# A change to a kernel

A Trainium2 kernel in Tile for eight cores. Each change is traced through the code before it is run; then its result is given, and at the end why.

## The inputs

From the reference program:

~~~python
kernel_name = 'mk_decoder_postln_d1_seqx_r8_4dee4f'
~~~

The reference program's inputs, by name, type and shape, before any split over the cores:

~~~text
x: bfloat16 [16, 56, 128]
ctx_768: bfloat16 [16, 1500, 96]
L0_attn_in_proj_w: bfloat16 [128, 288]
L0_attn_conv_w: bfloat16 [4, 1, 288]
L0_attn_conv_b: bfloat16 [288]
L0_attn_theta: bfloat16 [1, 1, 32, 4, 4]
L0_attn_decay_slopes: bfloat16 [28]
L0_attn_anchor_slopes: bfloat16 [4]
L0_attn_score_scale: bfloat16 [32]
L0_attn_deriv_logits: bfloat16 [3]
L0_attn_norm_scale: bfloat16 [32]
L0_attn_W_re: bfloat16 [16, 4]
L0_attn_W_im: bfloat16 [16, 4]
L0_attn_out_proj_w: bfloat16 [128, 128]
L0_xattn_Wq: bfloat16 [128, 128]
L0_xattn_bq: bfloat16 [128]
L0_xattn_Wk: bfloat16 [96, 128]
L0_xattn_bk: bfloat16 [128]
L0_xattn_Wv: bfloat16 [96, 128]
L0_xattn_bv: bfloat16 [128]
L0_ffn_Wr: bfloat16 [8, 128]
L0_ffn_br: bfloat16 [8]
L0_ffn_W1: bfloat16 [8, 512, 128]
L0_ffn_b1: bfloat16 [8, 512]
L0_ffn_W2: bfloat16 [8, 128, 512]
L0_ffn_b2: bfloat16 [8, 128]
L0_ffn_gamma: bfloat16 [128]
L0_ffn_beta: bfloat16 [128]
~~~

## The kernel

This version passes the check below.

~~~python
import math
import concourse.bass as bass
import concourse.tile as tile
from concourse import mybir
ACT = mybir.ActivationFunctionType
OP = mybir.AluOpType
AX = mybir.AxisListType
F32 = mybir.dt.float32
F16 = mybir.dt.float16
BF = mybir.dt.bfloat16
E = mybir.EngineType
U32 = mybir.dt.uint32
I32 = mybir.dt.int32
SHARD = ("core_a", "core_b", "hbm")
MAGIC = 12582912.0
TWO_PI = 6.283185
T = 128
def input_shard_spec():
    return {
        "x": (SHARD, None, None),
        "ctx_768": (SHARD, None, None),
        "L0_ffn_W1": (SHARD, None, None),
        "L0_ffn_b1": (SHARD, None),
        "L0_ffn_W2": (SHARD, None, None),
    }
def bcast(ap, parts):
    return ap.unsqueeze(0).broadcast_to([parts] + list(ap.shape))
def kernel(tc: tile.TileContext, ins: dict, outs: list) -> None:
    nc = tc.nc
    V, S, G, PE, SY = nc.vector, nc.scalar, nc.gpsimd, nc.tensor, nc.sync
    ins = {k: v[tuple(slice(None) for _ in v.shape)] for k, v in ins.items()}
    A = {k[8:]: v for k, v in ins.items() if k.startswith("L0_attn_")}
    X = {k[9:]: v for k, v in ins.items() if k.startswith("L0_xattn_")}
    Fn = {k[7:]: v for k, v in ins.items() if k.startswith("L0_ffn_")}
    x_in, ctx_in, out = ins["x"], ins["ctx_768"], outs[0][:, :, :]
    groups = [list(range(8))]
    with (
        tc.tile_pool(name="sb", bufs=1) as sb,
        tc.tile_pool(name="ps", bufs=1, space=bass.MemoryType.PSUM) as ps,
        tc.manual_schedule(engines={E.PE, E.Activation, E.DVE, E.SP}),
    ):
        def st(shape, dt, name):
            return sb.tile(shape, dt, name=name)
        psum = ps.tile([128, 8, 512], F32, name="psum")
        def pt(bank, shape, dt=F32):
            v = psum[0:shape[0], bank]
            v = v.bitcast(BF) if dt == BF else v
            v = v[:, 0:math.prod(shape[1:])]
            if len(shape) == 3:
                v = v.rearrange("p (a b) -> p a b", a=shape[1])
            if len(shape) == 4:
                v = v.rearrange("p (a b c) -> p a b c", a=shape[1], b=shape[2])
            return v
        x_bf = st([56, 2, 128], BF, "x_bf")
        SY.dma_start(out=x_bf[:], in_=x_in.rearrange("b l d -> l b d"))
        cw = st([4, 288], BF, "cw")
        S.dma_start(out=cw[:], in_=A["conv_w"].rearrange("j o c -> j (o c)"))
        S.preload_act_table_set("natural_log_exp_and_others")
        w_in = st([128, 288], BF, "w_in")
        SY.dma_start(out=w_in[:], in_=A["in_proj_w"])
        sl = st([T, 32], BF, "sl")
        SY.dma_start(out=sl[:, 0:28], in_=bcast(A["decay_slopes"], T))
        SY.dma_start(out=sl[:, 28:32], in_=bcast(A["anchor_slopes"], T))
        ssc = st([T, 32], BF, "ssc")
        SY.dma_start(out=ssc[:], in_=bcast(A["score_scale"], T))
        dl = st([T, 3], BF, "dl")
        SY.dma_start(out=dl[:], in_=bcast(A["deriv_logits"], T))
        th = st([T, 512], BF, "th")
        SY.dma_start(out=th[:], in_=bcast(A["theta"].flatten(), T))
        wq = st([128, 128], BF, "wq")
        SY.dma_start(out=wq[:], in_=X["Wq"])
        wk = st([96, 128], BF, "wk")
        SY.dma_start(out=wk[:], in_=X["Wk"])
        wo = st([128, 128], BF, "wo")
        SY.dma_start(out=wo[:], in_=A["out_proj_w"])
        w1 = st([128, 4, 128], BF, "w1")
        SY.dma_start(out=w1[:], in_=Fn["W1"].rearrange("e (p c) d -> p (e c) d", c=4))
        b1 = st([128, 4], BF, "b1")
        SY.dma_start(out=b1[:], in_=Fn["b1"].rearrange("e (p c) -> p (e c)", c=4))
        ctr = st([125, 2, 12, 96], BF, "ctr")
        SY.dma_start(out=ctr[:].rearrange("p b c d -> p b (c d)"), in_=ctx_in.rearrange("b (p c) d -> p b (c d)", c=12))
        w2 = st([128, 512], BF, "w2")
        SY.dma_start(out=w2[:], in_=Fn["W2"].rearrange("e d f -> d (e f)"))
        bq = st([128, 1], BF, "bq")
        SY.dma_start(out=bq[:], in_=X["bq"].unsqueeze(1))
        wv = st([96, 128], BF, "wv")
        SY.dma_start(out=wv[:], in_=X["Wv"])
        bvb = st([T, 128], BF, "bvb")
        SY.dma_start(out=bvb[:], in_=bcast(X["bv"], T))
        wr = st([8, 128], BF, "wr")
        SY.dma_start(out=wr[:], in_=Fn["Wr"])
        br = st([T, 8], BF, "br")
        SY.dma_start(out=br[:], in_=bcast(Fn["br"], T))
        b2 = st([8, 128], BF, "b2")
        SY.dma_start(out=b2[:], in_=Fn["b2"])
        gam = st([T, 128], BF, "gam")
        SY.dma_start(out=gam[:], in_=bcast(Fn["gamma"], T))
        bet = st([T, 128], BF, "bet")
        SY.dma_start(out=bet[:], in_=bcast(Fn["beta"], T))
        pool_order = tc.manual_schedule(engines={E.Pool})
        pool_order.__enter__()
        wz = st([128, 128], BF, "wz")
        V.memset(wz[:], 0.0)
        p_warm = pt(7, [128, 128])
        def warm(n):
            for _ in range(n):
                PE.matmul(p_warm[:], wz[:], wz[:], start=True, stop=True)
        idb = st([128, 128], BF, "idb")
        V.memset(idb[:], 1.0)
        G.affine_select(out=idb[:], in_=idb[:], pattern=[[1, 128]], compare_op=OP.is_equal,
                        fill=0.0, base=0, channel_multiplier=-1)
        par = st([T, 1], I32, "par")
        G.iota(par[:], pattern=[[0, 1]], base=0, channel_multiplier=1)
        cb = st([1, 288], BF, "cb")
        G.dma_start(out=cb[:], in_=A["conv_b"].unsqueeze(0))
        wri = st([4, 2, 16], BF, "wri")
        for r, k in enumerate(("W_re", "W_im")):
            G.dma_start(out=wri[:, r], in_=A[k].rearrange("(h m) o -> h (m o)", h=4))
        nsb = st([4, 2, 4], BF, "nsb")
        G.dma_start(out=nsb[:], in_=A["norm_scale"].rearrange("(r h m) -> h r m", r=2, h=4))
        xT = st([128, 128], BF, "xT")
        V.memset(xT[:], 0.0)
        zx, zg, zs = st([128, 131], BF, "zx"), st([128, 131], BF, "zg"), st([32, 131], BF, "zs")
        for z in (zx, zg, zs):
            V.memset(z[:, 0:3], 0.0)
        ones = st([1, 128], BF, "ones")
        V.memset(ones[:], 1.0)
        epst = st([128, 1], F32, "epst")
        V.memset(epst[:], 1e-5)
        hpi = st([T, 1], F32, "hpi")
        V.memset(hpi[:], math.pi / 2)
        lnb = st([128, 1], F32, "lnb")
        V.memset(lnb[:], -10.0 * math.log(2.0))
        r2c = st([T, 128], BF, "r2c")
        tri = st([T, T], BF, "tri")
        V.memset(tri[:], 1.0)
        blk = st([128, 32, 4], BF, "blk")
        V.memset(blk[:], 1.0)
        pos0 = st([T, 1], I32, "pos0")
        V.tensor_scalar(pos0[:], par[:], 63, None, OP.bitwise_and)
        npos = st([T, 32], F32, "npos")
        V.tensor_scalar(npos[:, 0:28], pos0[:].broadcast_to([T, 28]), 55.0, -55.0, OP.min, OP.add)
        V.tensor_scalar(npos[:, 28:32], pos0[:].broadcast_to([T, 4]), 55.0, -1.0, OP.min, OP.mult)
        sel = st([4, 32, 4], BF, "sel")
        V.tensor_scalar(sel[:], idb[0:4, 0:4].unsqueeze(1).broadcast_to([4, 32, 4]), -1.0, None, OP.mult)
        cen = st([128, 128], BF, "cen")
        V.tensor_scalar(cen[:], idb[:], -1.0 / 128, None, OP.add)
        idf = st([128, 128], F32, "idf")
        V.tensor_copy(idf[:], idb[:])
        G.affine_select(out=tri[:], in_=tri[:], pattern=[[1, T]], compare_op=OP.is_ge,
                        fill=0.0, base=0, channel_multiplier=-1)
        G.memset(tri[0:64, 64:128], 0.0)
        cwT = st([128, 3, 4], F32, "cwT")
        dg = st([128, 4, 128], BF, "dg")
        wns4 = st([4, 8, 4], BF, "wns4")
        def pool_mid():
            G.tensor_tensor(dg[:], idb[:].unsqueeze(1).broadcast_to([128, 4, 128]), cwT[:, 1].unsqueeze(2).broadcast_to([128, 4, 128]), OP.mult)
            G.affine_select(out=blk[:], in_=blk[:], pattern=[[-4, 32], [0, 4]], compare_op=OP.is_ge,
                            fill=0.0, base=0, channel_multiplier=1)
            G.affine_select(out=blk[:], in_=blk[:], pattern=[[4, 32], [0, 4]], compare_op=OP.is_ge,
                            fill=0.0, base=3, channel_multiplier=-1)
            G.tensor_tensor(wns4[:], wri[:].rearrange("p r (m o) -> p (r m) o", o=4),
                            nsb[:].rearrange("p r m -> p (r m)").unsqueeze(2).broadcast_to([4, 8, 4]), OP.mult)
        p_wn = pt(4, [128, 32], F32)
        wns = st([128, 8, 4], BF, "wns")
        bd = st([128, 8, 32, 4], BF, "bd")
        wn_mm = lambda: PE.matmul(p_wn[:], sel[:].rearrange("p k h -> p (k h)"), wns4[:].rearrange("p r o -> p (r o)"), start=True, stop=True)
        wn_cp = lambda: V.tensor_copy(wns[:].rearrange("p r o -> p (r o)"), p_wn[:])
        def pool_bd(r):
            G.tensor_tensor(bd[:, 4 * r:4 * r + 4], blk[:].unsqueeze(1).broadcast_to([128, 4, 32, 4]),
                            wns[:, 4 * r:4 * r + 4].unsqueeze(2).broadcast_to([128, 4, 32, 4]), OP.mult)
        w1m = st([128, 4, 128], BF, "w1m")
        def make_w1m():
            G.tensor_tensor(w1m[:, :, 0:127], w1[:, :, 0:127], w1[:, :, 127:128].broadcast_to([128, 4, 127]), OP.subtract)
            G.tensor_copy(w1m[:, :, 127], b1[:])
        bqx = st([128, 128], BF, "bqx")
        iot = st([T, 8], F32, "iot")
        warm(6)
        p_xT = pt(0, [128, 2, 64], BF)
        for b in range(2):
            PE.transpose(p_xT[:, b, 0:56], x_bf[:, b], idb[0:56, 0:56])
        p_cw = pt(3, [128, 3, 4], BF)
        for n in (2, 0, 1):
            c = min(128, 288 - 128 * n)
            PE.transpose(p_cw[0:c, n], cw[:, 128 * n:128 * n + c], idb[0:4, 0:4])
        V.tensor_copy(xT[:].rearrange("d (b l) -> d b l", b=2)[:, :, 0:56], p_xT[:, :, 0:56])
        V.tensor_copy(cwT[0:32, 2], p_cw[0:32, 2])
        V.tensor_copy(cwT[:, 0:2], p_cw[:, 0:2])
        ds = st([32, 4, 32], BF, "ds")
        V.tensor_tensor(ds[:], idb[0:32, 0:32].unsqueeze(1).broadcast_to([32, 4, 32]), cwT[0:32, 2].unsqueeze(2).broadcast_to([32, 4, 32]), OP.mult)
        dx = st([128, 4, 128], BF, "dx")
        for j in range(4):
            V.tensor_scalar(dx[:, j], idb[:], cwT[:, 0, j:j + 1], None, OP.mult)
        pool_mid()
        xTv = xT[:]
        p_zs, p_zx, p_zg = pt(4, [32, T]), pt(0, [128, T]), pt(6, [128, T])
        PE.matmul(p_zs[:], w_in[:, 256:288], xTv, start=True, stop=True)
        PE.matmul(p_zx[:], w_in[:, 0:128], xTv, start=True, stop=True)
        PE.matmul(p_zg[:], w_in[:, 128:256], xTv, start=True, stop=True)
        S.copy(zs[:, 3:131], p_zs[:])
        S.copy(zx[:, 3:131], p_zx[:])
        na = st([T, 32], F32, "na")
        S.activation(na[:], sl[:], ACT.Abs)
        sp = st([T, 32], F32, "sp")
        V.scalar_tensor_tensor(sp[:], sl[:], 0.0, npos[:], OP.max, OP.mult)
        p_sr = pt(5, [T, 32], F32)
        p_x = pt(1, [T, 128], F32)
        p_g = pt(2, [128, T], F32)
        for j in range(4):
            PE.matmul(p_sr[:], zs[:, j:j + T], ds[:, j], start=j == 0, stop=False)
        PE.matmul(p_sr[:], ones[:], cb[:, 256:288], start=False, stop=True)
        PE.matmul(p_x[:], ones[:], cb[:, 0:128], start=True, stop=False)
        for j in range(4):
            PE.matmul(p_x[:], zx[:, j:j + T], dx[:, j], start=False, stop=j == 3)
        xv = p_x[:]
        warm(6)
        spe = st([T, 32], F32, "spe")
        S.activation(spe[:], na[:], ACT.Exp, scale=-1.0)
        spl = st([T, 32], F32, "spl")
        S.activation(spl[:], spe[:], ACT.Ln, bias=1.0)
        S.copy(zg[:, 3:131], p_zg[:])
        s1 = st([T, 32], F32, "s1")
        V.tensor_tensor(s1[:], p_sr[:], ssc[:], OP.mult)
        s2 = st([T, 32], F32, "s2")
        V.tensor_scalar(s2[:], s1[:], 20.0, -20.0, OP.min, OP.max)
        dmx = st([T, 1], F32, "dmx")
        V.tensor_reduce(dmx[:], dl[:], AX.X, OP.max, negate=True)
        dec = st([T, 32], F32, "dec")
        V.tensor_tensor(dec[:], spl[:], npos[:], OP.mult)
        s3 = st([T, 32], F32, "s3")
        V.tensor_tensor(s3[:], s2[:], sp[:], OP.add)
        arg = st([T, 32], F32, "arg")
        V.tensor_tensor(arg[:], dec[:], s3[:], OP.add)
        de = st([T, 3], F32, "de")
        dsum = st([T, 1], F32, "dsum")
        S.activation(de[:], dl[:], ACT.Exp, bias=dmx[:], accum_out=dsum[:])
        pwx = st([T, 32, 4], BF, "pwx")
        S.activation(pwx[:], arg[:].unsqueeze(2).broadcast_to([T, 32, 4]), ACT.Exp)
        S.preload_act_table_set("silu_and_others")
        ph = st([T, 4, 128], F32, "ph")
        rr = st([T, 4, 128], F32, "rr")
        uu = st([T, 4, 128], F16, "uu")
        ua = st([T, 4, 128], F16, "ua")
        sc = st([T, 2, 2, 2, 128], BF, "sc")
        rem = st([T, 2, 4, 128], BF, "rem")
        thv = th[:].rearrange("t (k m) -> t m k", m=4)
        hsl = [slice(0, 2), slice(2, 4)]
        i16 = mybir.dt.int16
        for hs in hsl:
            V.scalar_tensor_tensor(ph[:, hs], xv.unsqueeze(1).broadcast_to([T, 2, 128]), 1.0 / (2 * math.pi), thv[:, hs], OP.mult, OP.mult)
        for hs in hsl:
            V.tensor_scalar(rr[:, hs], ph[:, hs], MAGIC, MAGIC, OP.add, OP.subtract)
        pl = st([T, 128], F32, "pl")
        pl2 = st([T, 128], F32, "pl2")
        pp = st([T, 128], BF, "pp")
        V.tensor_tensor(uu[:, 0:2], ph[:, 0:2], rr[:, 0:2], OP.subtract)
        V.tensor_scalar(pl[:], xv, de[:, 2:3], de[:, 1:2], OP.mult, OP.subtract)
        V.tensor_scalar(ua[:, 0:2].bitcast(i16), uu[:, 0:2].bitcast(i16), 0x7FFF, None, OP.bitwise_and)
        V.tensor_tensor(uu[:, 2:4], ph[:, 2:4], rr[:, 2:4], OP.subtract)
        V.tensor_tensor(pl2[:], pl[:], xv, OP.mult)
        V.tensor_scalar(ua[:, 2:4].bitcast(i16), uu[:, 2:4].bitcast(i16), 0x7FFF, None, OP.bitwise_and)
        for h, hs in enumerate(hsl):
            S.activation(sc[:, h, 1], uu[:, hs], ACT.Sin, scale=TWO_PI)
            S.activation(sc[:, h, 0], ua[:, hs], ACT.Sin, scale=-TWO_PI, bias=hpi[:])
        scl = 1.0 / math.sqrt(128.0)
        p_den = pt(3, [128, T], F32)
        PE.matmul(p_den[:], pwx[:].rearrange("t k h -> t (k h)"), tri[:], start=True, stop=True)
        warm(3)
        for j in range(4):
            PE.matmul(p_g[:], dg[:, j], zg[:, j:j + T], start=j == 0, stop=False)
        PE.matmul(p_g[:], cb[:, 128:256], ones[:], start=False, stop=True)
        ctxT = st([96, 2, 12, 125], BF, "ctxT")
        def ctx_tr(i):
            p = pt((5, 6, 4)[i], [96, 2, 4, 128], BF)
            for b in range(2):
                for c in range(4):
                    PE.transpose(p[:, b, c, 0:125], ctr[:, b, 4 * i + c], idb[0:125, 0:125])
            return p
        p_w3 = pt(6, [128, 3, 128], F32)
        PE.matmul(p_w3[:, 0], wq[:], cen[:], start=True, stop=True)
        PE.matmul(p_w3[:, 1], wo[:], idb[:], start=True, stop=True)
        PE.matmul(p_w3[:, 2, 0:96], wk[:], idb[0:96, 0:96], start=True, stop=True)
        wn_mm()
        warm(11)
        wn_cp()
        V.scalar_tensor_tensor(pp[:], pl2[:], de[:, 0:1], pwx[:].rearrange("t k h -> t (k h)"), OP.subtract, OP.mult)
        pool_bd(0)
        pool_bd(1)
        G.tensor_copy(bqx[:], bq[:].broadcast_to([128, 128]))
        make_w1m()
        wrc = st([8, 128], F32, "wrc")
        wrm = st([8, 2], F32, "wrm")
        wrT = st([128, 8], F32, "wrT")
        G.iota(iot[:], pattern=[[1, 8]], base=0, channel_multiplier=0, allow_small_or_imprecise_dtypes=True)
        gt = st([128, T], F32, "gt")
        S.activation(gt[:], p_g[:], ACT.Silu)
        w3 = st([128, 3, 128], BF, "w3")
        wqT, woT, wkT = w3[:, 0], w3[:, 1], w3[:, 2, 0:96]
        S.copy(w3[:].rearrange("p a b -> p (a b)")[:, 0:352], p_w3[:].rearrange("p a b -> p (a b)")[:, 0:352])
        S.preload_act_table_set("natural_log_exp_and_others")
        for h in range(2):
            V.tensor_tensor(rem[:, h], sc[:, h].rearrange("t r m k -> t (r m) k"), pp[:].unsqueeze(1).broadcast_to([T, 4, 128]), OP.mult)
        dn = st([128, T], F32, "dn")
        V.tensor_scalar(dn[:], p_den[:], 1e-4, dsum[:], OP.max, OP.mult)
        dn3 = st([128, T], F32, "dn3")
        num = st([128, 2, 4, T], BF, "num")
        sq = st([128, 2, 4, T], BF, "sq")
        p_n = []
        for h in range(2):
            p = pt(h, [128, 4, T])
            for m in range(4):
                PE.matmul(p[:, m], rem[:, h, m], tri[:], start=True, stop=True)
            p_n.append(p)
        p_a = pt(4, [128, 96], F32)
        PE.matmul(p_a[:], wqT, wkT, start=True, stop=True)
        wa = st([128, 96], BF, "wa")
        p_t0 = ctx_tr(0)
        V.tensor_copy(num[:, 0], p_n[0][:])
        S.activation(sq[:, 1], p_n[1][:], ACT.Square)
        V.scalar_tensor_tensor(dn3[:], dn[:], 32e-5, dn[:], OP.mult, OP.mult)
        V.tensor_tensor(sq[:, 0], num[:, 0], num[:, 0], OP.mult)
        V.tensor_copy(num[:, 1], p_n[1][:])
        S.copy(wa[:], p_a[:])
        wrj = st([8, 128], F32, "wrj")
        S.activation(wrj[:], wr[:], ACT.Copy, accum_out=wrm[:, 0:1])
        G.tensor_scalar(wrm[:, 1:2], wrm[:, 0:1], -1.0 / 128, None, OP.mult)
        G.tensor_scalar(wrc[:], wr[:], wrm[:, 1:2], None, OP.add)
        pool_order.__exit__(None, None, None)
        warm(6)
        p_y = pt(2, [128, T], F32)
        p_ms = pt(3, [128, T], F32)
        blkf = blk[:].rearrange("p k o -> p (k o)")
        order = [(h, r, m) for h in range(2) for r in range(2) for m in range(2)]
        def y_mm(h):
            for n, (r, m) in enumerate([(0, 0), (0, 1), (1, 0), (1, 1)]):
                PE.matmul(p_y[:], bd[:, 4 * r + 2 * h + m].rearrange("p k o -> p (k o)"), num[:, h, 2 * r + m],
                          start=h == 0 and n == 0, stop=h == 1 and n == 3)
        PE.matmul(p_ms[:], idf[:], dn3[:], start=True, stop=False)
        for n in range(4):
            PE.matmul(p_ms[:], blkf, sq[:, 0, n], start=False, stop=False)
        for n in range(4):
            PE.matmul(p_ms[:], blkf, sq[:, 1, n], start=False, stop=n == 3)
        y_mm(0)
        y_mm(1)
        p_b = pt(4, [128, 2, 96], F32)
        PE.matmul(p_b[:, 0], woT, wa[:], start=True, stop=True)
        PE.matmul(p_b[:, 1], bqx[:], wkT, start=True, stop=True)
        wsh = st([128, 8, 128], BF, "wsh")
        wall = st([128, 8, 8, 128], BF, "wall")
        cwo = st([128, 2, 96], BF, "cwo")
        lv = st([128, T], F32, "lv")
        S.activation(lv[:], p_ms[:], ACT.Ln, scale=2.0 ** -25)
        gr = st([128, T], F32, "gr")
        S.activation(gr[:], lv[:], ACT.Exp, scale=-0.5, bias=lnb[:])
        S.copy(cwo[:], p_b[:])
        S.copy(ctxT[:, :, 0:4], p_t0[:, :, :, 0:125])
        yg0 = st([128, T], F32, "yg0")
        V.tensor_tensor(yg0[:], p_y[:], gt[:], OP.mult)
        yg = st([128, T], BF, "yg")
        V.tensor_tensor(yg[:], yg0[:], gr[:], OP.mult)
        p_o = pt(0, [T, 128], F32)
        PE.matmul(p_o[:], xTv, idb[:], start=True, stop=False)
        p_q = pt(1, [96, T], F32)
        PE.matmul(p_q[:], wa[:], xTv, start=True, stop=False)
        p_t1 = ctx_tr(1)
        PE.matmul(p_o[:], yg[:], wo[:], start=False, stop=True)
        PE.matmul(p_q[:], cwo[:, 0], yg[:], start=False, stop=False)
        p_t2 = ctx_tr(2)
        p_w = pt(5, [128, 8, 128], BF)
        for c in range(4):
            PE.transpose(p_w[:, c], w1m[:, c], idb[:])
            PE.transpose(p_w[:, 4 + c], w2[:, c::4], idb[:])
        cnt = [0]
        def stats(src, eps=epst[:]):
            i = cnt[0] = cnt[0] + 1
            bs = st([T, 6], F32, f"bs{i}")
            V.bn_stats(bs[:], src)
            mv = st([T, 2], F32, f"mv{i}")
            V.bn_aggr(mv[:], bs[:])
            l = st([T, 1], F32, f"ll{i}")
            S.activation(l[:], mv[:, 1:2], ACT.Ln, bias=eps)
            return mv, l
        def rstd(l):
            rs = st([T, 1], F32, f"rs{cnt[0]}")
            S.activation(rs[:], l[:], ACT.Exp, scale=-0.5)
            return rs
        mv1, l1 = stats(p_o[:])
        V.tensor_copy(ctxT[:, :, 4:8], p_t1[:, :, :, 0:125])
        sd1 = st([T, 1], F32, "sd1")
        S.activation(sd1[:], l1[:], ACT.Exp, scale=0.5)
        rs1 = rstd(l1)
        zc = st([T, 96], BF, "zc")
        V.tensor_scalar(zc[:], cwo[:, 1], sd1[:], None, OP.mult)
        PE.matmul(p_q[:], zc[:], idb[:], start=False, stop=True)
        p_wr = pt(6, [128, 8], F32)
        PE.transpose(p_wr[:], wrc[:], idf[0:8, 0:8])
        S.copy(ctxT[:, :, 8:12], p_t2[:, :, :, 0:125])
        qk = st([96, T], BF, "qk")
        V.tensor_scalar(qk[:], p_q[:], scl, None, OP.mult)
        V.tensor_copy(wrT[:], p_wr[:])
        S.copy(wsh[:], p_w[:])
        with tc.collective(replica_groups=groups, shared_outs=[wall[:]], sems=1) as cc:
            (recv,) = cc.sems
            inc = cc.remote_dma_broadcast_einops(wall[:].rearrange("p e c f -> p e (c f)"), wsh[:].rearrange("p c f -> p (c f)"),
                                                 remote_sem=recv, repeat="R p f -> S p R f")
            cc.wait_inc(recv, inc, acquire=[wall[:]])
        nm = st([T, 3], F32, "nm")
        nb = st([T, 3], F32, "nb")
        ssum = st([T, 3], F32, "ssum")
        ex = st([T, 12, 125], BF, "ex")
        exT = st([125, 12, T], BF, "exT")
        octT = st([96, 3, T], BF, "octT")
        x1 = st([T, 128], F32, "x1")
        x1v = st([T, 128], F32, "x1v")
        p_s = [pt(b, [T, 500]) for b in (2, 3, 1)]
        p_e = [pt(b, [125, 4, T], BF) for b in (4, 6, 5)]
        p_oc = [pt(b, [96, T]) for b in (2, 3, 0)]
        p_O = [pt(b, [T, 128]) for b in (1, 2, 3)]
        def scores(i):
            for b in range(2):
                PE.matmul(p_s[i][64 * b:64 * b + 64], qk[:, 64 * b:64 * b + 64], ctxT[:, b, 4 * i:4 * i + 4].rearrange("d c p -> d (c p)"),
                          start=True, stop=True)
        def smax(i):
            V.tensor_reduce(nm[:, i:i + 1], p_s[i], AX.X, OP.max, negate=True)
            if i == 0:
                V.tensor_tensor(nb[:, 0:1], nm[:, 0:1], rs1[:], OP.mult)
            else:
                V.scalar_tensor_tensor(nb[:, i:i + 1], nm[:, i:i + 1], rs1[:], nb[:, i - 1:i], OP.mult, OP.min)
        def sexp(i):
            S.activation(ex[:, 4 * i:4 * i + 4].rearrange("q c p -> q (c p)"), p_s[i], ACT.Exp, bias=nb[:, i:i + 1],
                         scale=rs1[:], accum_out=ssum[:, i:i + 1])
        def extr(i):
            for c in range(4):
                PE.transpose(p_e[i][:, c], ex[:, 4 * i + c], idb[:])
        def excp(i, ts=slice(0, T)):
            V.tensor_copy(exT[:, 4 * i:4 * i + 4, ts], p_e[i][:, :, ts])
        def pctx(i, bs=(0, 1)):
            for b in bs:
                for c in range(4):
                    PE.matmul(p_oc[i][:, 64 * b:64 * b + 64], ctr[:, b, 4 * i + c], exT[:, 4 * i + c, 64 * b:64 * b + 64], start=c == 0, stop=c == 3)
        def pv(i):
            PE.matmul(p_O[i], octT[:, i], wv[:], start=True, stop=True)
        V.tensor_scalar(x1[:], p_o[:], mv1[:, 0:1], rs1[:], OP.subtract, OP.mult)
        scores(0)
        scores(1)
        scores(2)
        warm(10)
        smax(0)
        sexp(0)
        smax(1)
        sexp(1)
        smax(2)
        sexp(2)
        ff = st([T, 2], F32, "ff")
        S.activation(ff[:], nb[:, 0:2], ACT.Exp, scale=-1.0, bias=nb[:, 2:3])
        extr(0)
        warm(6)
        excp(0)
        extr(1)
        warm(2)
        V.tensor_tensor(x1v[:], x1[:], bvb[:], OP.add)
        excp(1)
        pctx(0)
        extr(2)
        S.copy(octT[:, 0], p_oc[0])
        pctx(1)
        sa = st([T, 3], F32, "sa")
        V.scalar_tensor_tensor(sa[:, 0:1], ssum[:, 0:1], ff[:, 0:1], ssum[:, 2:3], OP.mult, OP.add)
        excp(2, slice(0, 64))
        V.scalar_tensor_tensor(sa[:, 1:2], ssum[:, 1:2], ff[:, 1:2], sa[:, 0:1], OP.mult, OP.add)
        excp(2, slice(64, T))
        S.copy(octT[:, 1], p_oc[1])
        pv(0)
        pctx(2, (0,))
        pctx(2, (1,))
        pv(1)
        o0 = st([T, 128], F32, "o0")
        S.activation(o0[:], p_O[0], ACT.Copy, scale=ff[:, 0:1])
        S.copy(octT[:, 2], p_oc[2])
        a0 = st([T, 128], F32, "a0")
        V.scalar_tensor_tensor(a0[:], x1v[:], sa[:, 1:2], o0[:], OP.mult, OP.add)
        a1 = st([T, 128], F32, "a1")
        V.scalar_tensor_tensor(a1[:], p_O[1], ff[:, 1:2], a0[:], OP.mult, OP.add)
        warm(3)
        pv(2)
        warm(9)
        r2 = st([T, 128], F32, "r2")
        V.tensor_tensor(r2[:], p_O[2], a1[:], OP.add)
        V.scalar_tensor_tensor(sa[:, 2:3], sa[:, 1:2], 1e-5, sa[:, 1:2], OP.mult, OP.mult)
        mv2, l2 = stats(r2[:], sa[:, 2:3])
        S.activation(r2c[:, 127:128], l2[:], ACT.Exp, scale=0.5)
        p_r2 = pt(4, [128, T], F32)
        PE.transpose(p_r2[:], r2[:], idf[:])
        warm(6)
        r2T = st([128, T], F32, "r2T")
        V.tensor_copy(r2T[:], p_r2[:])
        V.tensor_scalar(r2c[:, 0:127], r2[:, 0:127], mv2[:, 0:1], None, OP.subtract)
        rs2 = rstd(l2)
        p_lg = pt(6, [T, 8], F32)
        PE.matmul(p_lg[:], r2T[:], wrT[:], start=True, stop=True)
        p_x2b = pt(1, [128, T], BF)
        PE.transpose(p_x2b[:], r2c[:], idb[:])
        x2T = st([128, T], BF, "x2T")
        S.copy(x2T[:], p_x2b[:])
        warm(2)
        hT = st([128, 8, 4, T], BF, "hT")
        p_h = [None] * 8
        def first(e):
            p_h[e] = pt((0, 2, 3, 1)[e % 4], [128, 4, T])
            for c in range(4):
                PE.matmul(p_h[e][:, c], wall[:, e, c], x2T[:], start=True, stop=True)
        def relu(e, eng):
            if eng is S:
                S.activation(hT[:, e], p_h[e][:], ACT.Relu)
            else:
                V.tensor_scalar(hT[:, e], p_h[e][:], 0.0, None, OP.max)
        p_oe = [None] * 8
        def second(e):
            p_oe[e] = pt((5, 4, 6)[e % 3], [T, 128])
            for c in range(4):
                PE.matmul(p_oe[e][:], hT[:, e, c], wall[:, e, 4 + c], start=c == 0, stop=c == 3)
        x2 = st([T, 128], F32, "x2")
        xbt = st([T, 128], F32, "xbt")
        lg = st([T, 8], F32, "lg")
        V.scalar_tensor_tensor(lg[:], p_lg[:], rs2[:], br[:], OP.mult, OP.add)
        mx = st([T, 8], F32, "mx")
        V.max(mx[:], lg[:])
        nm1 = st([T, 1], F32, "nm1")
        V.tensor_scalar(nm1[:], mx[:, 0:1], -1.0, None, OP.mult)
        ix = st([T, 8], U32, "ix")
        V.max_index(ix[:], mx[:], lg[:])
        ew = st([T, 1], F32, "ew")
        S.activation(ew[:], mx[:, 1:2], ACT.Exp, bias=nm1[:])
        G.tensor_scalar(x2[:], r2[:], mv2[:, 0:1], rs2[:], OP.subtract, OP.mult)
        G.tensor_tensor(xbt[:], x2[:], bet[:], OP.add)
        ixf = st([T, 2], F32, "ixf")
        V.tensor_copy(ixf[:], ix[:, 0:2])
        ra = st([T, 8], F32, "ra")
        rb = st([T, 8], F32, "rb")
        rw = st([T, 8], F32, "rw")
        rwb = st([T, 8], F32, "rwb")
        ew1 = st([T, 1], F32, "ew1")
        V.tensor_scalar(ew1[:], ew[:], 1.0, None, OP.add)
        V.tensor_scalar(ra[:], iot[:], ixf[:, 0:1], None, OP.is_equal)
        tw1 = st([T, 1], F32, "tw1")
        V.reciprocal(tw1[:], ew1[:])
        V.tensor_scalar(rb[:], iot[:], ixf[:, 1:2], ew[:], OP.is_equal, OP.mult)
        rab = st([T, 8], F32, "rab")
        V.tensor_tensor(rab[:], ra[:], rb[:], OP.add)
        V.tensor_scalar(rw[:], rab[:], tw1[:], rs2[:], OP.mult, OP.mult)
        V.tensor_scalar(rwb[:], rab[:], tw1[:], None, OP.mult)
        acc = [None, None]
        def combine(e):
            old, nacc = acc[e % 2], st([T, 128], F32, f"acc{e}")
            V.scalar_tensor_tensor(nacc[:], p_oe[e], rw[:, e:e + 1], old, OP.mult, OP.add)
            acc[e % 2] = nacc[:]
        accb = st([T, 128], F32, "accb")
        acc[0], acc[1] = x2[:], accb[:]
        p_rT = psum[0:8, 7, 128:256]
        p_b2 = psum[0:T, 7, 256:384]
        rT = st([8, T], BF, "rT")
        for e in range(4):
            first(e)
        relu(0, S)
        relu(1, S)
        second(0)
        first(4)
        PE.transpose(p_rT, rwb[:], idf[:])
        relu(2, S)
        relu(3, V)
        second(1)
        first(5)
        S.copy(rT[:], p_rT)
        PE.matmul(p_b2, rT[:], b2[:], start=True, stop=True)
        relu(4, S)
        S.copy(accb[:], p_b2)
        combine(0)
        second(2)
        first(6)
        combine(1)
        relu(5, S)
        second(3)
        relu(6, S)
        first(7)
        relu(7, S)
        for e in range(4, 8):
            combine(e - 2)
            second(e)
        combine(6)
        combine(7)
        accs = st([T, 128], F32, "accs")
        V.tensor_tensor(accs[:], acc[0], acc[1], OP.add)
        acc = accs[:]
        mv3, l3 = stats(acc)
        rs3 = rstd(l3)
        y4 = st([T, 128], F32, "y4")
        V.scalar_tensor_tensor(y4[:], acc, mv3[:, 0:1], gam[:], OP.subtract, OP.mult)
        y5 = st([T, 128], F32, "y5")
        V.scalar_tensor_tensor(y5[:], y4[:], rs3[:], xbt[:], OP.mult, OP.add)
        mv4, l4 = stats(y5[:])
        rs4 = rstd(l4)
        mine = st([T, 128], BF, "mine")
        V.tensor_scalar(mine[:], y5[:], mv4[:, 0:1], rs4[:], OP.subtract, OP.mult)
        every = st([64, 8, 2, 128], BF, "every")
        with tc.collective(replica_groups=groups, shared_outs=[every[:]], sems=1) as cc:
            (recv,) = cc.sems
            inc = cc.remote_dma_broadcast_einops(every[:], mine[:], remote_sem=recv, repeat="R (p q) f -> S p R q f", sizes={"q": 2})
            cc.wait_inc(recv, inc, acquire=[every[:]])
        for b in range(2):
            (SY, S)[b].dma_start(out=out.rearrange("(r b) (l q) d -> b l r (q d)", b=2, q=2)[b],
                                 in_=every[32 * b:32 * b + 28].rearrange("p r q d -> p r (q d)"))
~~~

## The check

Each version is built for the chip and then run in the instruction-level simulator with its race detector on. The run must end, and the outputs must be finite and agree with the reference within bounds. A version can fail by a data race, a semaphore race, a deadlock, NaN or inf, wrong values, a read of memory that it has not written, or a refusal by the build. The simulator fills memory that was never written with NaN and refuses most reads of bytes that still belong to an earlier tile. Tile gives a tile its slot at its first write; tiles of one tag take their slots in the order in which the code first writes them, while other ready work may be reordered; a deadlock over slots is found when the kernel is built. The race detector takes semaphore waits and drains, with what follows from them, as order. Queue order serves between TensorE's matmuls and transposes, except in the row-tile case below; on another engine it does not order a compute instruction's write after an earlier compute instruction's read, whatever the distance. It also counts as data races, when nothing orders them, two engines on one PSUM bank and 32-partition quadrant, reads included; two matmuls from different row tiles of one tiling mode into one bank and quadrant; and two Pool instructions in which different Q7 cores both read or both write the same 16 partitions, the cores being counted from each operand's start partition. A wait on an engine's compute instruction covers its earlier compute instructions. Most reads of SBUF or PSUM bytes last written under another tensor's name are refused, padding included.

## Change 1, to the kernel above

~~~diff
--- before.py
+++ after.py
@@ -15,6 +15,7 @@
 MAGIC = 12582912.0
 TWO_PI = 6.283185
 T = 128
+C = 112
 def input_shard_spec():
     return {
         "x": (SHARD, None, None),
@@ -123,6 +124,8 @@
         zx, zg, zs = st([128, 131], BF, "zx"), st([128, 131], BF, "zg"), st([32, 131], BF, "zs")
         for z in (zx, zg, zs):
             V.memset(z[:, 0:3], 0.0)
+        yg = st([128, T], BF, "yg")
+        V.memset(yg[:], 0.0)
         ones = st([1, 128], BF, "ones")
         V.memset(ones[:], 1.0)
         epst = st([128, 1], F32, "epst")
@@ -153,14 +156,16 @@
         cwT = st([128, 3, 4], F32, "cwT")
         dg = st([128, 4, 128], BF, "dg")
         wns4 = st([4, 8, 4], BF, "wns4")
-        def pool_mid():
+        def pool_dg():
             G.tensor_tensor(dg[:], idb[:].unsqueeze(1).broadcast_to([128, 4, 128]), cwT[:, 1].unsqueeze(2).broadcast_to([128, 4, 128]), OP.mult)
+        def pool_wns4():
+            G.tensor_tensor(wns4[:], wri[:].rearrange("p r (m o) -> p (r m) o", o=4),
+                            nsb[:].rearrange("p r m -> p (r m)").unsqueeze(2).broadcast_to([4, 8, 4]), OP.mult)
+        def pool_blk():
             G.affine_select(out=blk[:], in_=blk[:], pattern=[[-4, 32], [0, 4]], compare_op=OP.is_ge,
                             fill=0.0, base=0, channel_multiplier=1)
             G.affine_select(out=blk[:], in_=blk[:], pattern=[[4, 32], [0, 4]], compare_op=OP.is_ge,
                             fill=0.0, base=3, channel_multiplier=-1)
-            G.tensor_tensor(wns4[:], wri[:].rearrange("p r (m o) -> p (r m) o", o=4),
-                            nsb[:].rearrange("p r m -> p (r m)").unsqueeze(2).broadcast_to([4, 8, 4]), OP.mult)
         p_wn = pt(4, [128, 32], F32)
         wns = st([128, 8, 4], BF, "wns")
         bd = st([128, 8, 32, 4], BF, "bd")
@@ -191,7 +196,7 @@
         dx = st([128, 4, 128], BF, "dx")
         for j in range(4):
             V.tensor_scalar(dx[:, j], idb[:], cwT[:, 0, j:j + 1], None, OP.mult)
-        pool_mid()
+        pool_dg()
         xTv = xT[:]
         p_zs, p_zx, p_zg = pt(4, [32, T]), pt(0, [128, T]), pt(6, [128, T])
         PE.matmul(p_zs[:], w_in[:, 256:288], xTv, start=True, stop=True)
@@ -205,15 +210,14 @@
         V.scalar_tensor_tensor(sp[:], sl[:], 0.0, npos[:], OP.max, OP.mult)
         p_sr = pt(5, [T, 32], F32)
         p_x = pt(1, [T, 128], F32)
-        p_g = pt(2, [128, T], F32)
+        p_g = pt(2, [128, 2, 56])
         for j in range(4):
             PE.matmul(p_sr[:], zs[:, j:j + T], ds[:, j], start=j == 0, stop=False)
         PE.matmul(p_sr[:], ones[:], cb[:, 256:288], start=False, stop=True)
         PE.matmul(p_x[:], ones[:], cb[:, 0:128], start=True, stop=False)
         for j in range(4):
             PE.matmul(p_x[:], zx[:, j:j + T], dx[:, j], start=False, stop=j == 3)
-        xv = p_x[:]
-        warm(6)
+        warm(8)
         spe = st([T, 32], F32, "spe")
         S.activation(spe[:], na[:], ACT.Exp, scale=-1.0)
         spl = st([T, 32], F32, "spl")
@@ -246,29 +250,36 @@
         thv = th[:].rearrange("t (k m) -> t m k", m=4)
         hsl = [slice(0, 2), slice(2, 4)]
         i16 = mybir.dt.int16
+        xv = st([T, 128], F32, "xv")
+        V.tensor_copy(xv[:], p_x[:])
         for hs in hsl:
-            V.scalar_tensor_tensor(ph[:, hs], xv.unsqueeze(1).broadcast_to([T, 2, 128]), 1.0 / (2 * math.pi), thv[:, hs], OP.mult, OP.mult)
+            V.scalar_tensor_tensor(ph[:, hs], xv[:].unsqueeze(1).broadcast_to([T, 2, 128]), 1.0 / (2 * math.pi), thv[:, hs], OP.mult, OP.mult)
         for hs in hsl:
             V.tensor_scalar(rr[:, hs], ph[:, hs], MAGIC, MAGIC, OP.add, OP.subtract)
-        pl = st([T, 128], F32, "pl")
-        pl2 = st([T, 128], F32, "pl2")
+        pl = st([T, 3, 128], F32, "pl")
         pp = st([T, 128], BF, "pp")
-        V.tensor_tensor(uu[:, 0:2], ph[:, 0:2], rr[:, 0:2], OP.subtract)
-        V.tensor_scalar(pl[:], xv, de[:, 2:3], de[:, 1:2], OP.mult, OP.subtract)
-        V.tensor_scalar(ua[:, 0:2].bitcast(i16), uu[:, 0:2].bitcast(i16), 0x7FFF, None, OP.bitwise_and)
-        V.tensor_tensor(uu[:, 2:4], ph[:, 2:4], rr[:, 2:4], OP.subtract)
-        V.tensor_tensor(pl2[:], pl[:], xv, OP.mult)
-        V.tensor_scalar(ua[:, 2:4].bitcast(i16), uu[:, 2:4].bitcast(i16), 0x7FFF, None, OP.bitwise_and)
+        G.tensor_scalar(pl[:, 0], xv[:], de[:, 2:3], de[:, 1:2], OP.mult, OP.subtract)
+        G.tensor_tensor(pl[:, 1], pl[:, 0], xv[:], OP.mult)
+        pool_wns4()
+        G.tensor_scalar(pl[:, 2], pl[:, 1], de[:, 0:1], None, OP.subtract)
+        G.tensor_tensor(pp[:], pl[:, 2], pwx[:].rearrange("t k h -> t (k h)"), OP.mult)
+        pool_blk()
+        for hs in hsl:
+            V.tensor_tensor(uu[:, hs], ph[:, hs], rr[:, hs], OP.subtract)
+            V.tensor_scalar(ua[:, hs].bitcast(i16), uu[:, hs].bitcast(i16), 0x7FFF, None, OP.bitwise_and)
         for h, hs in enumerate(hsl):
             S.activation(sc[:, h, 1], uu[:, hs], ACT.Sin, scale=TWO_PI)
             S.activation(sc[:, h, 0], ua[:, hs], ACT.Sin, scale=-TWO_PI, bias=hpi[:])
         scl = 1.0 / math.sqrt(128.0)
-        p_den = pt(3, [128, T], F32)
-        PE.matmul(p_den[:], pwx[:].rearrange("t k h -> t (k h)"), tri[:], start=True, stop=True)
+        tri3 = tri[:].rearrange("p (b l) -> p b l", b=2)[:, :, 0:56]
+        p_den = pt(3, [128, 2, 56])
+        PE.matmul(p_den, pwx[:].rearrange("t k h -> t (k h)"), tri3, start=True, stop=True)
+        p_den = pt(3, [128, C])
         warm(3)
         for j in range(4):
-            PE.matmul(p_g[:], dg[:, j], zg[:, j:j + T], start=j == 0, stop=False)
-        PE.matmul(p_g[:], cb[:, 128:256], ones[:], start=False, stop=True)
+            PE.matmul(p_g, dg[:, j], zg[:, j:j + T].rearrange("p (b l) -> p b l", b=2)[:, :, 0:56], start=j == 0, stop=False)
+        PE.matmul(p_g, cb[:, 128:256], ones[:].rearrange("p (b l) -> p b l", b=2)[:, :, 0:56], start=False, stop=True)
+        p_g = pt(2, [128, C])
         ctxT = st([96, 2, 12, 125], BF, "ctxT")
         def ctx_tr(i):
             p = pt((5, 6, 4)[i], [96, 2, 4, 128], BF)
@@ -281,9 +292,8 @@
         PE.matmul(p_w3[:, 1], wo[:], idb[:], start=True, stop=True)
         PE.matmul(p_w3[:, 2, 0:96], wk[:], idb[0:96, 0:96], start=True, stop=True)
         wn_mm()
-        warm(11)
+        warm(13)
         wn_cp()
-        V.scalar_tensor_tensor(pp[:], pl2[:], de[:, 0:1], pwx[:].rearrange("t k h -> t (k h)"), OP.subtract, OP.mult)
         pool_bd(0)
         pool_bd(1)
         G.tensor_copy(bqx[:], bq[:].broadcast_to([128, 128]))
@@ -292,45 +302,39 @@
         wrm = st([8, 2], F32, "wrm")
         wrT = st([128, 8], F32, "wrT")
         G.iota(iot[:], pattern=[[1, 8]], base=0, channel_multiplier=0, allow_small_or_imprecise_dtypes=True)
-        gt = st([128, T], F32, "gt")
+        gt = st([128, C], F32, "gt")
         S.activation(gt[:], p_g[:], ACT.Silu)
+        S.preload_act_table_set("natural_log_exp_and_others")
+        dn = st([128, C], F32, "dn")
+        V.tensor_scalar(dn[:], p_den[:], 1e-4, dsum[:], OP.max, OP.mult)
+        dn3 = st([128, C], F32, "dn3")
+        V.scalar_tensor_tensor(dn3[:], dn[:], 32e-5, dn[:], OP.mult, OP.mult)
+        for h in range(2):
+            V.tensor_tensor(rem[:, h], sc[:, h].rearrange("t r m k -> t (r m) k"), pp[:].unsqueeze(1).broadcast_to([T, 4, 128]), OP.mult)
+        num = st([128, 2, 4, C], BF, "num")
+        sq = st([128, 2, 4, C], BF, "sq")
+        p_n = []
+        for h in range(2):
+            p = pt(h, [128, 4, C])
+            for m in range(4):
+                PE.matmul(p[:, m].rearrange("p (b l) -> p b l", b=2), rem[:, h, m], tri3, start=True, stop=True)
+            p_n.append(p)
+        V.tensor_copy(num[:, 0], p_n[0][:])
+        S.activation(sq[:, 1], p_n[1][:], ACT.Square)
+        V.tensor_tensor(sq[:, 0], num[:, 0], num[:, 0], OP.mult)
+        V.tensor_copy(num[:, 1], p_n[1][:])
         w3 = st([128, 3, 128], BF, "w3")
         wqT, woT, wkT = w3[:, 0], w3[:, 1], w3[:, 2, 0:96]
         S.copy(w3[:].rearrange("p a b -> p (a b)")[:, 0:352], p_w3[:].rearrange("p a b -> p (a b)")[:, 0:352])
-        S.preload_act_table_set("natural_log_exp_and_others")
-        for h in range(2):
-            V.tensor_tensor(rem[:, h], sc[:, h].rearrange("t r m k -> t (r m) k"), pp[:].unsqueeze(1).broadcast_to([T, 4, 128]), OP.mult)
-        dn = st([128, T], F32, "dn")
-        V.tensor_scalar(dn[:], p_den[:], 1e-4, dsum[:], OP.max, OP.mult)
-        dn3 = st([128, T], F32, "dn3")
-        num = st([128, 2, 4, T], BF, "num")
-        sq = st([128, 2, 4, T], BF, "sq")
-        p_n = []
-        for h in range(2):
-            p = pt(h, [128, 4, T])
-            for m in range(4):
-                PE.matmul(p[:, m], rem[:, h, m], tri[:], start=True, stop=True)
-            p_n.append(p)
-        p_a = pt(4, [128, 96], F32)
-        PE.matmul(p_a[:], wqT, wkT, start=True, stop=True)
-        wa = st([128, 96], BF, "wa")
-        p_t0 = ctx_tr(0)
-        V.tensor_copy(num[:, 0], p_n[0][:])
-        S.activation(sq[:, 1], p_n[1][:], ACT.Square)
-        V.scalar_tensor_tensor(dn3[:], dn[:], 32e-5, dn[:], OP.mult, OP.mult)
-        V.tensor_tensor(sq[:, 0], num[:, 0], num[:, 0], OP.mult)
-        V.tensor_copy(num[:, 1], p_n[1][:])
-        S.copy(wa[:], p_a[:])
         wrj = st([8, 128], F32, "wrj")
         S.activation(wrj[:], wr[:], ACT.Copy, accum_out=wrm[:, 0:1])
         G.tensor_scalar(wrm[:, 1:2], wrm[:, 0:1], -1.0 / 128, None, OP.mult)
         G.tensor_scalar(wrc[:], wr[:], wrm[:, 1:2], None, OP.add)
         pool_order.__exit__(None, None, None)
-        warm(6)
-        p_y = pt(2, [128, T], F32)
-        p_ms = pt(3, [128, T], F32)
+        p_t0 = ctx_tr(0)
+        p_y = pt(2, [128, C])
+        p_ms = pt(3, [128, C])
         blkf = blk[:].rearrange("p k o -> p (k o)")
-        order = [(h, r, m) for h in range(2) for r in range(2) for m in range(2)]
         def y_mm(h):
             for n, (r, m) in enumerate([(0, 0), (0, 1), (1, 0), (1, 1)]):
                 PE.matmul(p_y[:], bd[:, 4 * r + 2 * h + m].rearrange("p k o -> p (k o)"), num[:, h, 2 * r + m],
@@ -340,6 +344,9 @@
             PE.matmul(p_ms[:], blkf, sq[:, 0, n], start=False, stop=False)
         for n in range(4):
             PE.matmul(p_ms[:], blkf, sq[:, 1, n], start=False, stop=n == 3)
+        p_a = pt(4, [128, 96], F32)
+        PE.matmul(p_a[:], wqT, wkT, start=True, stop=True)
+        wa = st([128, 96], BF, "wa")
         y_mm(0)
         y_mm(1)
         p_b = pt(4, [128, 2, 96], F32)
@@ -348,16 +355,17 @@
         wsh = st([128, 8, 128], BF, "wsh")
         wall = st([128, 8, 8, 128], BF, "wall")
         cwo = st([128, 2, 96], BF, "cwo")
-        lv = st([128, T], F32, "lv")
+        lv = st([128, C], F32, "lv")
         S.activation(lv[:], p_ms[:], ACT.Ln, scale=2.0 ** -25)
-        gr = st([128, T], F32, "gr")
+        S.copy(wa[:], p_a[:])
+        gr = st([128, C], F32, "gr")
         S.activation(gr[:], lv[:], ACT.Exp, scale=-0.5, bias=lnb[:])
         S.copy(cwo[:], p_b[:])
         S.copy(ctxT[:, :, 0:4], p_t0[:, :, :, 0:125])
-        yg0 = st([128, T], F32, "yg0")
+        yg0 = st([128, C], F32, "yg0")
         V.tensor_tensor(yg0[:], p_y[:], gt[:], OP.mult)
-        yg = st([128, T], BF, "yg")
-        V.tensor_tensor(yg[:], yg0[:], gr[:], OP.mult)
+        yg3 = lambda v: v.rearrange("p (b l) -> p b l", b=2)
+        V.tensor_tensor(yg3(yg[:])[:, :, 0:56], yg3(yg0[:]), yg3(gr[:]), OP.mult)
         p_o = pt(0, [T, 128], F32)
         PE.matmul(p_o[:], xTv, idb[:], start=True, stop=False)
         p_q = pt(1, [96, T], F32)
~~~

### Trace

1. The diff, hunk by hunk.
   - `C = 112` is added.
   - `yg` [128,128] BF is allocated early and zeroed by VectorE.
   - `pool_mid` is split into `pool_dg`, `pool_wns4` and `pool_blk`.
   - `pool_dg()` is called where `pool_mid()` stood.
   - `p_g` becomes [128,2,56] in bank 2; `warm(6)` becomes `warm(8)`; `xv` is no longer the PSUM view.
   - `xv` is an SBUF tile copied from `p_x` (bank 1). The polynomial goes to Pool in `pl` [T,3,128] and `pp`; `pool_wns4` and `pool_blk` follow among them.
   - `tri3` drops columns 56–63 and 120–127; `p_den` (bank 3) and `p_g` (bank 2) hold 112 columns.
   - `warm(11)` becomes `warm(13)`; VectorE's `pp` write goes.
   - `gt`, `dn`, `dn3`, `num` and `sq` become C wide; the `w3` copy moves after the numerators; `p_a` and `ctx_tr(0)` leave the block.
   - `p_t0`, `p_y` and `p_ms` follow `pool_order`'s exit; `warm(6)` and `order` go.
   - `p_a` (bank 4) and the `wa` tile now come after the `p_ms` matmuls.
   - `S.copy(wa[:], p_a[:])` now comes after `lv`; `lv`, `gr` and `yg0` are C wide; `yg` is written through a strided view.

2. Shapes of the narrow width. `tri[:]` viewed as (2,64) and cut to 0:56 gives 2×56 = 112 moving columns, and `pt(3, [128, 2, 56])` takes 112 contiguous fp32. Renaming it with `pt(3, [128, C])` covers the same 112 words. For `p_n`, `pt(h, [128, 4, C])` is 448 fp32, or 1792 bytes of a 2048-byte bank; m=0 covers 0–111, m=1 covers 112–223 and m=3 covers 336–447. Each is its own start/stop matmul, so a later `first_mm` clearing bits costs no earlier data. All sizes agree.

3. Does `yg` have unwritten columns? The final write covers 0–55 and 64–119. `V.memset(yg[:], 0.0)` covers all 128, so the padding columns 56–63 and 120–127 hold zeros when `p_o` and `p_q` read them. The memset line closes it.

4. Is `zg` read in range? `zg[:, j:j + T]` for j=0 reaches 0–127 and for j=3 reaches 3–130. Columns 0–2 come from the memset and 3–130 from `S.copy(zg[:, 3:131], p_zg[:])`. Cutting to 56 of 64 only narrows it. Closed.

5. New Pool operands. `xv`, `de`, `pl`, `pwx` and `pp` are all SBUF, so the rule that GpSimd cannot touch PSUM, stated by the Trainium skill in "PSUM — Partial Sum Buffer", is kept; copying `p_x` into `xv` makes that true. `de` and `pwx` are written by ScalarE earlier in the text. `pl[:, 0]`, `pl[:, 1]` and `pl[:, 2]` are written in turn before being read, and each starts at partition 0. The value is ((x·de2 − de1)·x − de0)·pwx, the same as the removed VectorE lines.

6. Do the split Pool parts precede their readers? `wn_mm()` reads `wns4`; `pool_wns4()` is printed earlier, inside the polynomial. `pool_bd(0)` reads `blk` and `wns`; `pool_blk()` and `wn_cp()` are printed earlier. `dg` is made by `pool_dg()` before the `p_g` matmuls. All in order.

7. The `w3` move. `p_w3` is in bank 6 and is read by `S.copy(w3...)` after the `num` lines. Next users of bank 6 are `ctx_tr(1)` and `p_wr`, both later. `wqT` and `wkT` are first read by the `p_a` matmul, which is after that copy. Closed.

8. `ctx_tr(0)` uses bank 5, last used by `p_sr`, which `s1` read long before. Closed.

9. The `p_a`, `wa`, `p_b` order. In the old text `PE.matmul(p_a...)`, then `S.copy(wa[:], p_a[:])`, then much later `PE.matmul(p_b[:, 0], woT, wa[:], start=True, stop=True)`. In the new text the sequence is: the `p_ms` matmuls; `PE.matmul(p_a[:], wqT, wkT, ...)`; `wa = st([128, 96], BF, "wa")`; `y_mm(0)`; `y_mm(1)`; `p_b = pt(4, [128, 2, 96], F32)`; and then two unchanged lines between the hunks. The hunk ends at old line 345 and the next starts at old 348, so 346 and 347 are exactly the two `p_b` matmuls. New numbering agrees: 344+9 = 353, and the next hunk begins at 355.

10. So where is `wa` first written? The copy is added after `S.activation(lv[:], p_ms[:], ACT.Ln, ...)`, which is after `wsh`, `wall`, `cwo` and `lv`, hence after `PE.matmul(p_b[:, 0], woT, wa[:], ...)`. Is there any earlier writer? `wa` has no memset, and its own tile name is created just above. The matmul is therefore traced as a read with no producer.

11. Could the dependency tracking delay that matmul until the copy? Dependencies follow the traced order, and PE and Activation are under `manual_schedule`. The copy, traced later, can only be a write after that read, so it waits for the matmul instead of feeding it. The matmul consumes `wa` at 128×96 with nothing ever written into it. No loop or second trip supplies contents.

12. A second consequence lies in bank 4: `p_b[:, 0]` covers fp32 columns 0–95 of bank 4, the columns of `p_a`. Traced order puts that write before `S.copy(wa[:], p_a[:])`, so the copy would take `p_b`'s data, not WqᵀWk. Even with readable bytes, `p_q` would be wrong. That fault is met later.

13. The remaining changes: `yg3(yg0[:])` and `yg3(gr[:])` are [128,2,56] and match the output slice; `dn3` at 112 columns matches `p_ms` at 112. No trouble there.

14. Weighing. The read of `wa` ahead of its only write holds on every schedule and comes before the overwrite of `p_a` by `p_b` matters. A tile read with no earlier write is expected to be reported as a read of unwritten memory; a slot stall or build refusal over the same read is a lesser possibility, and a NaN spreading from the unwritten fill another. The forecast is a read of never-written memory.

Verdict before the run: it reads memory that it has not written, or goes out of bounds (chance of passing: 3 in 100).

### Result

The version read memory that it had not written, or went out of bounds.

~~~text
concourse.bass_interp.WorkerFailure: Worker process crashed during simulation: 1 (exit code 1), 2 (exit code 1), 3 (exit code 1), 4 (exit code 1), 5 (exit code 1), 6 (exit code 1), 7 (exit code 1), 8 (exit code 1)
Worker 1 raised RuntimeError: Attempt to read data for sbuf tensor wa_395 (id: 94) accessed memory that's uninitialized
(The other workers' errors are in this exception's `raised`, and on stderr.)
~~~

## Trying a fix

Steps 9 to 11 found this: the message's uninitialized `wa_395`, raised by worker 1, is `wa`, read by the `p_b[:, 0]` matmul ahead of its only copy. Step 12's overwrite of `p_a` shares the cause. Moving both `p_b` matmuls below the copy cures both and keeps `lv` first.

~~~diff
--- before.py
+++ after.py
@@ -351,6 +351,4 @@
         y_mm(1)
         p_b = pt(4, [128, 2, 96], F32)
-        PE.matmul(p_b[:, 0], woT, wa[:], start=True, stop=True)
-        PE.matmul(p_b[:, 1], bqx[:], wkT, start=True, stop=True)
         wsh = st([128, 8, 128], BF, "wsh")
         wall = st([128, 8, 8, 128], BF, "wall")
@@ -359,4 +357,6 @@
         S.activation(lv[:], p_ms[:], ACT.Ln, scale=2.0 ** -25)
         S.copy(wa[:], p_a[:])
+        PE.matmul(p_b[:, 0], woT, wa[:], start=True, stop=True)
+        PE.matmul(p_b[:, 1], bqx[:], wkT, start=True, stop=True)
         gr = st([128, C], F32, "gr")
         S.activation(gr[:], lv[:], ACT.Exp, scale=-0.5, bias=lnb[:])
~~~

The copy now fills `wa` from the finished `p_a`, and the `p_b` matmuls wait for it before they rewrite bank 4. `cwo` still reads `p_b` later. The waits run from TensorE to ScalarE and back without a cycle, since `lv` and the copy need only earlier matmuls. What remains is a second fault in the Pool polynomial or the 112-column views that the early stop hid; the sizes and orders there agree. Chance of passing: 88 in 100.

The patched version passed the check.

The pass confirms that the order of `wa`'s write and read was the fault that stopped the run, and no second one showed. The patch cures it, though it was not run on a chip. `PE.matmul(p_b[:, 1], bqx[:], wkT, ...)` needs no `wa`, so its move was not tested alone. The copy could instead go right under `wa`'s allocation, which puts it ahead of `lv`; that was not run.

## Why change 1 failed

The deciding rule, that unwritten memory may as a rule not be read, is the check's. Before the change, `S.copy(wa[:], p_a[:])` stood inside the `pool_order` block, well above both `p_b` matmuls, so Tile's dependency from the traced order protected the read and the bank.

A chip would be harmed as well (not run): the product would use whatever `wa`'s bytes held, and by the code's order the copy would then take `p_b`'s data in place of `p_a`'s.

The trace in hindsight. The forecast was right, by the true cause. Steps 9 to 11 decided it. Step 9 located the `p_b` matmuls from hunk numbering, as unchanged lines between two hunks; they are printed in the full kernel, and the patch matched them there. Step 12's point stands, but its name for `p_a`, WqᵀWk, is false: `wqT` holds Wqᵀ·`cen` and `wkT` holds Wkᵀ, so `PE.matmul(p_a[:], wqT, wkT, ...)` gives `cen`·Wq·Wkᵀ. The result settles step 14's doubt between a read refusal, a build refusal and a NaN: the simulator refused the read. Step 12's second fault is absent from the patched version, where the copy comes before both `p_b` matmuls; no run showed its effect in the failing one.

To carry over. When a change moves a tile's only write later in a Tile kernel, check that every read of that tile, including those on unchanged lines between hunks, is still traced below it, and that the source of the moved write is not overwritten first.
